# A change to a kernel

A Trainium2 kernel in Tile. Each change is traced through the code before it is run; then its result is given, and at the end why.

## The inputs

The reference program's inputs, by name, type and shape:

~~~text
L0_attn_x: float32 [8, 1024, 256]
L0_attn_w_qkv: float32 [768, 256]
L0_attn_w_proj: float32 [256, 256]
L0_attn_b_proj: float32 [256]
L0_ffn_gate_w: float32 [16, 256]
L0_ffn_gate_b: float32 [16]
L0_ffn_We1: float32 [16, 256, 128]
L0_ffn_be1: float32 [16, 128]
L0_ffn_We2: float32 [16, 128, 256]
L0_ffn_be2: float32 [16, 256]
L0_ffn_We3: float32 [16, 256, 128]
L0_ffn_be3: float32 [16, 128]
L0_ffn_ws1: float32 [256, 256]
L0_ffn_bs1: float32 [256]
L0_ffn_ws2: float32 [256, 256]
L0_ffn_bs2: float32 [256]
L0_ffn_ws3: float32 [256, 256]
L0_ffn_bs3: float32 [256]
~~~

## The kernel

This version passes the check below. Lines that stand in the diff are not repeated here, as marked.

~~~python
from contextlib import ExitStack
# ... lines 2 to 10 stand in the diff
PSUM = bass.MemoryType.PSUM
P = 128
BIG = 3.0e38
LN_EPS = 1e-5
ATTN_EPS = 1.1920928955078125e-07
@with_exitstack
def macaron_kernel(
# ... lines 18 to 31 stand in the diff
    ws3: bass.AP,
    bs2: bass.AP,
    bcol: bass.AP,
    out: bass.AP,
# ... lines 36 to 43 stand in the diff
    TB = 512
    TPB = TB // P
# ... lines 46 to 113 stand in the diff
        out=headmask[:], in_=headmask[:], pattern=[[-HD, P // HD], [0, HD]],
        compare_op=ALU.is_ge, fill=0.0, base=0, channel_multiplier=1,
    )
    nc.gpsimd.affine_select(
        out=headmask[:], in_=headmask[:], pattern=[[HD, P // HD], [0, HD]],
# ... lines 119 to 184 stand in the diff
                nc.tensor.matmul(
                    pg[:, j, :], xnT[:, c, j * P : (j + 1) * P], gwT[:, c, :],
                    start=(c == 0), stop=(c == NC - 1),
                )
        sm = rp.tile([P, NT], F32, tag="sm", name=f"sm_{name}")
        pr = rp.tile([P, NT, E], F32, tag="pr", name=f"pr_{name}")
        nc.vector.tensor_reduce(sm[:], pg[:], axis=AX.X, op=ALU.max)
        nc.vector.tensor_tensor(
            pr[:], pg[:], sm[:].unsqueeze(2).to_broadcast([P, NT, E]), ALU.subtract
        )
        nc.scalar.activation(pr[:], pr[:], AF.Exp)
        nc.vector.tensor_reduce(sm[:], pr[:], axis=AX.X, op=ALU.add)
        nc.vector.reciprocal(sm[:], sm[:])
# ... lines 198 to 204 stand in the diff
        )
        pairs = sc.rearrange("p j (q two) -> p (j q) two", two=2)
        npair = NT * E // 2
        hi = rp.tile([P, npair], F32, tag="hi", name=f"hi_{name}")
        lo = rp.tile([P, npair], F32, tag="lo", name=f"lo_{name}")
        nc.vector.tensor_tensor(hi[:], pairs[:, :, 0], pairs[:, :, 1], ALU.max)
        nc.vector.tensor_tensor(lo[:], pairs[:, :, 0], pairs[:, :, 1], ALU.min)
        hv = hi.rearrange("p (g two) -> p g two", two=2)
        lv = lo.rearrange("p (g two) -> p g two", two=2)
        gs = rp.tile([P, NT, NG], F32, tag="gs", name=f"gs_{name}")
        g2 = rp.tile([P, NT * NG], F32, tag="g2", name=f"g2_{name}")
        l2 = rp.tile([P, NT * NG], F32, tag="l2", name=f"l2_{name}")
        gsv = gs.rearrange("p j g -> p (j g)")
        nc.vector.tensor_tensor(l2[:], lv[:, :, 0], lv[:, :, 1], ALU.max)
        nc.vector.tensor_tensor(g2[:], hv[:, :, 0], hv[:, :, 1], ALU.min)
# ... lines 220 to 427 stand in the diff
    import numpy as _np
    import concourse.bacc as _bacc
    from concourse.bass_utils import run_bass_kernel_spmd as _run
# ... lines 431 to 454 stand in the diff
    arrays, args = {}, []
    for name, v in given.items():
        v = _np.ascontiguousarray(v)
        arrays[f"in_{name}_dram"] = v
        args.append(
            nc.dram_tensor(
                f"in_{name}_dram", v.shape, mybir.dt.from_np(v.dtype), kind="ExternalInput"
            ).ap()
        )
    args.append(nc.dram_tensor("out_0_dram", _SHAPE, F32, kind="ExternalOutput").ap())
    with tile.TileContext(nc) as tc:
        macaron_kernel(tc, *args)
    r = _run(nc, [arrays], core_ids=[0])
    return r.results[0]["out_0_dram"]
~~~

## The check

Each version is built for the chip and then run in the instruction-level simulator with its race detector on. The run must end, and the outputs must be finite and agree with the reference within bounds. A version can fail by a data race, a semaphore race, a deadlock, NaN or inf, wrong values, a read of memory that it has not written, or a refusal by the build. The simulator fills memory that was never written with NaN and refuses most reads of bytes that still belong to an earlier tile. Tile gives a tile its slot at its first write; tiles of one tag take their slots in the order in which the code first writes them, while other ready work may be reordered; a deadlock over slots is found when the kernel is built.

## Change 1, to the kernel above

~~~diff
--- before.py
+++ after.py
@@ -2,9 +2,13 @@
 import concourse.bass as bass
 import concourse.tile as tile
 from concourse import mybir
+from concourse.ap import dram_disjoint_views
 from concourse.masks import make_identity
 from concourse._compat import with_exitstack
 F32 = mybir.dt.float32
+I32 = mybir.dt.int32
+BF16 = mybir.dt.bfloat16
+U32 = mybir.dt.uint32
 AF = mybir.ActivationFunctionType
 ALU = mybir.AluOpType
 AX = mybir.AxisListType
@@ -18,14 +22,13 @@
     ctx: ExitStack,
     tc: tile.TileContext,
     x: bass.AP,
-    w_qkvT: bass.AP,
+    w_qkT: bass.AP,
+    w_v: bass.AP,
     w_projT: bass.AP,
     b_proj: bass.AP,
     gate_wT: bass.AP,
     gate_b: bass.AP,
-    we1: bass.AP,
-    we2: bass.AP,
-    we3: bass.AP,
+    wexp: bass.AP,
     be2: bass.AP,
     ws1: bass.AP,
     ws2: bass.AP,
@@ -36,8 +39,10 @@
 ):
     nc = tc.nc
     B, N, D = x.shape
-    E, _, INTER = we1.shape
+    E = wexp.shape[1]
+    WROW = wexp.shape[2]
     HD = 16
+    H = D // HD
     NT = N // P
     NC = D // P
     NS = ws1.shape[1] // P
@@ -46,68 +51,80 @@
     NB = N // TB
     NG = 4
     EPG = E // NG
-    EQ = 4
-    assert INTER == P and TB % P == 0
+    T = B * N
+    K = 2
+    RB = 256
+    NR = RB // P
+    NBLK = (K * T) // RB + E - 1
+    CAP = T
+    VL = 8
+    NBP = -(-NBLK // VL) * VL
+    MB = T // RB
     const = ctx.enter_context(tc.tile_pool(name="const", bufs=1))
     wp = ctx.enter_context(tc.tile_pool(name="weights", bufs=1))
     xpool = ctx.enter_context(tc.tile_pool(name="xres", bufs=3))
-    xnp = ctx.enter_context(tc.tile_pool(name="xn", bufs=2))
-    fnp = ctx.enter_context(tc.tile_pool(name="ffn", bufs=2))
-    atp = ctx.enter_context(tc.tile_pool(name="attn", bufs=1))
-    zp = ctx.enter_context(tc.tile_pool(name="z", bufs=2))
-    hp = ctx.enter_context(tc.tile_pool(name="h", bufs=4))
-    rp = ctx.enter_context(tc.tile_pool(name="route", bufs=2))
+    big = ctx.enter_context(tc.tile_pool(name="big", bufs=3))
+    mid = ctx.enter_context(tc.tile_pool(name="mid", bufs=3))
+    rp = ctx.enter_context(tc.tile_pool(name="route", bufs=1))
     ps_h = ctx.enter_context(tc.tile_pool(name="ps_h", bufs=2, space=PSUM))
     ps_y = ctx.enter_context(tc.tile_pool(name="ps_y", bufs=2, space=PSUM))
     ps_m = ctx.enter_context(tc.tile_pool(name="ps_m", bufs=2, space=PSUM))
     x_v = x.rearrange("b (p j) d -> b p j d", p=P)
     out_v = out.rearrange("b (p j) d -> b p j d", p=P)
-    def load_x(b):
+    xs_d = tc.dram_tile([E * CAP, D], F32, name="xs_d")
+    ys_d = tc.dram_tile([NBLK * RB, D], F32, name="ys_d")
+    xk_d = [tc.dram_tile([P, NT, D], F32, name=f"xk_{b}") for b in range(B)]
+    xt_d = [tc.dram_tile([P, NC, N], F32, name=f"xt_{b}") for b in range(B)]
+    xs_views = dram_disjoint_views(xs_d, B * NT * K)
+    def load_x(b, src, pieces=1):
         xt = xpool.tile([P, NT, D], F32, tag="x", name=f"x_{b}")
-        nc.sync.dma_start(out=xt[:], in_=x_v[b])
+        n = NT // pieces
+        for i in range(pieces):
+            nc.sync.dma_start(
+                out=xt[:, i * n : (i + 1) * n, :], in_=src[:, i * n : (i + 1) * n, :]
+            )
         return xt
-    xs = {0: load_x(0)}
+    xs = {0: load_x(0, x_v[0], 4)}
     gwT = wp.tile([P, NC, E], F32, name="gwT")
     nc.sync.dma_start(out=gwT[:], in_=gate_wT.rearrange("(c p) e -> p c e", p=P))
     gb = const.tile([P, E], F32, name="gb")
     nc.sync.dma_start(out=gb[:], in_=gate_b.partition_broadcast(P))
-    bc = const.tile([P, 2 * E + 2 * NS], F32, name="bc")
+    bc = const.tile([P, 2 * NS], F32, name="bc")
     nc.sync.dma_start(out=bc[:], in_=bcol)
-    b2 = const.tile([P, D], F32, name="b2")
-    nc.gpsimd.memset(b2[:], 0.0)
-    nc.sync.dma_start(out=b2[0:E, :], in_=be2)
-    nc.sync.dma_start(out=b2[E : E + 1, :], in_=bs2)
-    bpj = const.tile([P, D], F32, name="bpj")
-    nc.sync.dma_start(out=bpj[:], in_=b_proj.partition_broadcast(P))
     ws1_sb = wp.tile([P, NC, NS * P], F32, name="ws1_sb")
     ws3_sb = wp.tile([P, NC, NS * P], F32, name="ws3_sb")
     ws2_sb = wp.tile([P, NS, D], F32, name="ws2_sb")
     nc.scalar.dma_start(out=ws1_sb[:], in_=ws1.rearrange("(c p) i -> p c i", p=P))
     nc.scalar.dma_start(out=ws3_sb[:], in_=ws3.rearrange("(c p) i -> p c i", p=P))
     nc.scalar.dma_start(out=ws2_sb[:], in_=ws2.rearrange("(s p) d -> p s d", p=P))
-    w1_sb, w3_sb, w2_sb = [], [], []
-    for g in range(E // EQ):
-        es = slice(g * EQ, (g + 1) * EQ)
-        for kept, name, src, pat in (
-            (w1_sb, "w1", we1, "e (c p) i -> p e c i"),
-            (w3_sb, "w3", we3, "e (c p) i -> p e c i"),
-            (w2_sb, "w2", we2, "e (c p) d -> p e c d"),
-        ):
-            inner = src.shape[2]
-            t = wp.tile([P, EQ, src.shape[1] // P, inner], F32, name=f"{name}_{g}")
-            nc.scalar.dma_start(out=t[:], in_=src[es].rearrange(pat, p=P))
-            kept.append(t)
-    wqkv_sb = wp.tile([P, NC, 3 * D], F32, name="wqkv_sb")
+    hb2 = const.tile([P, D], F32, name="hb2")
+    nc.sync.dma_start(out=hb2[:], in_=bs2.partition_broadcast(P))
+    nc.vector.tensor_scalar(hb2[:], hb2[:], 0.5, None, ALU.mult)
+    bpj = const.tile([P, D], F32, name="bpj")
+    nc.sync.dma_start(out=bpj[:], in_=b_proj.partition_broadcast(P))
+    xs[1] = load_x(1, x_v[1])
+    wall = wp.tile([P, E, WROW], F32, name="wall")
+    b2all = wp.tile([P, E, D], F32, name="b2all")
+    wqk_sb = wp.tile([P, NC, 2 * D], F32, name="wqk_sb")
+    wv_sb = wp.tile([P, NC, D], F32, name="wv_sb")
     wproj_sb = wp.tile([P, NC, D], F32, name="wproj_sb")
-    nc.sync.dma_start(out=wqkv_sb[:], in_=w_qkvT.rearrange("(c p) f -> p c f", p=P))
-    nc.sync.dma_start(out=wproj_sb[:], in_=w_projT.rearrange("(c p) f -> p c f", p=P))
+    def load_late_weights():
+        for g in range(4):
+            es = slice(g * E // 4, (g + 1) * E // 4)
+            nc.sync.dma_start(out=wall[:, es, :], in_=wexp[:, es, :])
+            nc.sync.dma_start(out=b2all[:, es, :], in_=be2[es].partition_broadcast(P))
+        nc.sync.dma_start(out=wqk_sb[:], in_=w_qkT.rearrange("(c p) f -> p c f", p=P))
+        nc.sync.dma_start(out=wv_sb[:], in_=w_v.rearrange("(c p) f -> p c f", p=P))
+        nc.sync.dma_start(out=wproj_sb[:], in_=w_projT.rearrange("(c p) f -> p c f", p=P))
     ident = const.tile([P, P], F32, name="ident")
     make_identity(nc, ident[:])
     eps_ln = const.tile([P, 1], F32, name="eps_ln")
     nc.gpsimd.memset(eps_ln[:], LN_EPS)
     rev = const.tile([P, E], F32, name="rev")
+    eoff = const.tile([P, E], F32, name="eoff")
     for e in range(E):
         nc.gpsimd.memset(rev[:, e : e + 1], float(E - e))
+        nc.gpsimd.memset(eoff[:, e : e + 1], float(e * CAP))
     headmask = const.tile([P, P // HD, HD], F32, name="headmask")
     nc.gpsimd.memset(headmask[:], 1.0)
     nc.gpsimd.affine_select(
@@ -119,66 +136,88 @@
         compare_op=ALU.is_ge, fill=0.0, base=HD - 1, channel_multiplier=-1,
     )
     mask2d = headmask.rearrange("p h d -> p (h d)")
-    caug = []
-    for i in range(2):
-        t = const.tile([P, NT, P], F32, name=f"caug_{i}")
-        nc.gpsimd.memset(t[:], 0.0)
-        nc.gpsimd.memset(t[:, :, E : E + 1], 1.0)
-        caug.append(t)
-    def layernorm_T(xt, xnT, name):
-        mv = rp.tile([P, NT, 2], F32, tag="mv", name=f"mv_{name}")
+    ones = const.tile([P, P], F32, name="ones")
+    nc.gpsimd.memset(ones[:], 1.0)
+    nlow = const.tile([P, P], F32, name="nlow")
+    nc.gpsimd.memset(nlow[:], -1.0)
+    nc.gpsimd.affine_select(
+        out=nlow[:], in_=nlow[:], pattern=[[-1, P]], compare_op=ALU.is_ge, fill=0.0,
+        base=0, channel_multiplier=1,
+    )
+    scanm = const.tile([P, E, NT], F32, name="scanm")
+    nc.gpsimd.memset(scanm[:], 1.0)
+    nc.gpsimd.memset(scanm[:, :, 0:1], 0.0)
+    iblk = const.tile([P, NBP], F32, name="iblk")
+    nc.gpsimd.iota(
+        iblk[:], pattern=[[1, NBP]], base=0, channel_multiplier=0,
+        allow_small_or_imprecise_dtypes=True,
+    )
+    imb = const.tile([P, MB], F32, name="imb")
+    nc.gpsimd.iota(
+        imb[:], pattern=[[RB, MB]], base=0, channel_multiplier=0,
+        allow_small_or_imprecise_dtypes=True,
+    )
+    def layernorm(xt, name):
+        mv = rp.tile([P, NT, 2], F32, tag="mv", name=f"mv_{name}", bufs=2)
         for j in range(NT):
             st = rp.tile([P, 6], F32, tag="st", name=f"st_{name}_{j}", bufs=4)
             nc.vector.bn_stats(out=st[:], in_=xt[:, j, :])
             nc.vector.bn_aggr(out=mv[:, j, :], in_=st[:])
-            if j == NT // 2 - 1:
-                yield
-        rstd = rp.tile([P, NT], F32, tag="rstd", name=f"rstd_{name}")
+        rstd = rp.tile([P, NT], F32, tag="rstd", name=f"rstd_{name}", bufs=2)
         nc.scalar.activation(rstd[:], mv[:, :, 1], AF.Sqrt, bias=eps_ln[:])
         nc.vector.reciprocal(rstd[:], rstd[:])
-        yield
+        nmr = rp.tile([P, NT], F32, tag="nmr", name=f"nmr_{name}", bufs=2)
+        nc.vector.scalar_tensor_tensor(nmr[:], mv[:, :, 0], -1.0, rstd[:], ALU.mult, ALU.mult)
+        xn = big.tile([P, NT, D], F32, tag="xn", name=f"xn_{name}", bufs=2)
+        for j in range(NT):
+            nc.scalar.activation(
+                xn[:, j, :], xt[:, j, :], AF.Identity, bias=nmr[:, j : j + 1],
+                scale=rstd[:, j : j + 1],
+            )
+        return xn
+    def transposed(xn, name):
+        xnT = big.tile([P, NC, N], F32, tag="xnT", name=f"xnT_{name}", bufs=3)
         for nb in range(NB):
-            xn = xnp.tile([P, TPB, D], F32, tag="xn", name=f"xn_{name}_{nb}")
-            for t in range(TPB):
-                j = nb * TPB + t
-                nc.vector.tensor_scalar(
-                    xn[:, t, :], xt[:, j, :], mv[:, j, 0:1], rstd[:, j : j + 1],
-                    ALU.subtract, ALU.mult,
-                )
             for c in range(NC):
                 pt = ps_m.tile([P, TPB, P], F32, tag="m", name=f"pt_{name}_{nb}_{c}")
                 for t in range(TPB):
-                    nc.tensor.transpose(pt[:, t, :], xn[:, t, c * P : (c + 1) * P], ident[:])
+                    nc.tensor.transpose(
+                        pt[:, t, :], xn[:, nb * TPB + t, c * P : (c + 1) * P], ident[:]
+                    )
                 nc.scalar.copy(
                     xnT[:, c, nb * TB : (nb + 1) * TB], pt.rearrange("p t n -> p (t n)")
                 )
-                yield
-    def pick_first_max(vals, n, name):
+        return xnT
+    def pick_first_max(vals, n, name, oh):
         mx = rp.tile([P, NT], F32, tag=f"mx{n}", name=f"mx_{name}")
         nc.vector.tensor_reduce(mx[:], vals, axis=AX.X, op=ALU.max)
-        oh = rp.tile([P, NT, n], F32, tag=f"oh{n}", name=f"oh_{name}", bufs=3)
-        nc.vector.tensor_tensor(
-            oh[:], vals, mx[:].unsqueeze(2).to_broadcast([P, NT, n]), ALU.is_equal
-        )
-        nc.vector.tensor_tensor(
-            oh[:], oh[:], rev[:, E - n : E].unsqueeze(1).to_broadcast([P, NT, n]), ALU.mult
-        )
-        nc.vector.tensor_reduce(mx[:], oh[:], axis=AX.X, op=ALU.max)
-        nc.vector.tensor_tensor(
-            oh[:], oh[:], mx[:].unsqueeze(2).to_broadcast([P, NT, n]), ALU.is_equal
-        )
-        return oh
-    def pick_top2(vals, n, name):
-        oh1 = pick_first_max(vals[:], n, f"{name}a")
+        nc.vector.tensor_tensor(
+            oh, vals, mx[:].unsqueeze(2).to_broadcast([P, NT, n]), ALU.is_equal
+        )
+        nc.vector.tensor_tensor(
+            oh, oh, rev[:, E - n : E].unsqueeze(1).to_broadcast([P, NT, n]), ALU.mult
+        )
+        nc.vector.tensor_reduce(mx[:], oh, axis=AX.X, op=ALU.max)
+        nc.vector.tensor_tensor(
+            oh, oh, mx[:].unsqueeze(2).to_broadcast([P, NT, n]), ALU.is_equal
+        )
+    def pick_top2(vals, n, name, oh1, oh2):
+        pick_first_max(vals, n, f"{name}a", oh1)
         rest = rp.tile([P, NT, n], F32, tag=f"rest{n}", name=f"rest_{name}")
-        nc.vector.scalar_tensor_tensor(rest[:], oh1[:], -BIG, vals[:], ALU.mult, ALU.add)
-        oh2 = pick_first_max(rest[:], n, f"{name}b")
-        nc.vector.tensor_tensor(oh1[:], oh1[:], oh2[:], ALU.add)
-        return oh1
-    n_prep = [0]
-    def ffn_prepare(xt, name, res):
-        xnT = fnp.tile([P, NC, N], F32, tag="xnT", name=f"xnT_{name}")
-        yield from layernorm_T(xt, xnT, name)
+        nc.vector.scalar_tensor_tensor(rest[:], oh1, -BIG, vals, ALU.mult, ALU.add)
+        pick_first_max(rest[:], n, f"{name}b", oh2)
+    class Route:
+        pass
+    def new_route(which):
+        r = Route()
+        r.oh = rp.tile([P, B * NT, K, E], BF16, tag="oh", name=f"oh_{which}")
+        r.row = rp.tile([P, B * NT, K], F32, tag="row", name=f"row_{which}")
+        r.cw = rp.tile([P, B * NT, K], F32, tag="cw", name=f"cw_{which}", bufs=2)
+        r.base = rp.tile([P, E], F32, tag="base", name=f"base_{which}", bufs=2)
+        nc.gpsimd.tensor_copy(r.base[:], eoff[:])
+        return r
+    def route(r, which, b, xnT):
+        name = f"{which}_{b}"
         pg = ps_m.tile([P, NT, E], F32, tag="m", name=f"pg_{name}")
         for j in range(NT):
             for c in range(NC):
@@ -198,7 +237,6 @@
         nc.vector.tensor_tensor(
             pr[:], pr[:], sm[:].unsqueeze(2).to_broadcast([P, NT, E]), ALU.mult
         )
-        yield
         sc = rp.tile([P, NT, E], F32, tag="sc", name=f"sc_{name}")
         nc.vector.tensor_tensor(
             sc[:], pr[:], gb[:].unsqueeze(1).to_broadcast([P, NT, E]), ALU.add
@@ -220,208 +258,394 @@
         nc.vector.tensor_tensor(g2[:], g2[:], l2[:], ALU.max)
         nc.vector.tensor_tensor(gsv, hv[:, :, 0], hv[:, :, 1], ALU.max)
         nc.vector.tensor_tensor(gsv, gsv, g2[:], ALU.add)
-        keep = pick_top2(gs, NG, f"g_{name}")
-        yield
-        nc.vector.tensor_scalar(keep[:], keep[:], BIG, -BIG, ALU.mult, ALU.add)
+        ka = rp.tile([P, NT, NG], F32, tag="ka", name=f"ka_{name}")
+        kb = rp.tile([P, NT, NG], F32, tag="kb", name=f"kb_{name}")
+        pick_top2(gs[:], NG, f"g_{name}", ka[:], kb[:])
+        nc.vector.tensor_tensor(ka[:], ka[:], kb[:], ALU.add)
+        nc.vector.tensor_scalar(ka[:], ka[:], BIG, -BIG, ALU.mult, ALU.add)
         scv = sc.rearrange("p j (g e) -> p (j g) e", e=EPG)
         nc.vector.tensor_tensor(
             scv, scv,
-            keep.rearrange("p j g -> p (j g)").unsqueeze(2).to_broadcast([P, NT * NG, EPG]),
+            ka.rearrange("p j g -> p (j g)").unsqueeze(2).to_broadcast([P, NT * NG, EPG]),
             ALU.add,
         )
-        top = pick_top2(sc, E, f"e_{name}")
-        yield
-        ca = caug[n_prep[0] % 2]
-        n_prep[0] += 1
-        nc.vector.tensor_tensor(ca[:, :, 0:E], top[:], pr[:], ALU.mult)
-        half = fnp.tile([P, NT, E], F32, tag="half", name=f"half_{name}")
-        nc.vector.tensor_scalar(half[:], ca[:, :, 0:E], 0.5, None, ALU.mult)
-        cT = fnp.tile([P, NT, P], F32, tag="cT", name=f"cT_{name}")
+        js = slice(b * NT, (b + 1) * NT)
+        oh = r.oh[:, js]
+        pick_top2(sc[:], E, f"e_{name}", oh[:, :, 0, :], oh[:, :, 1, :])
+        sel = rp.tile([P, E, NT], F32, tag="sel", name=f"sel_{name}")
+        cum = rp.tile([P, E, NT], F32, tag="cum", name=f"cum_{name}")
+        nc.vector.tensor_tensor(
+            sel.rearrange("p e j -> p j e"), oh[:, :, 0, :], oh[:, :, 1, :], ALU.add
+        )
+        nc.vector.tensor_tensor_scan(
+            cum.rearrange("p e j -> p (e j)"), scanm.rearrange("p e j -> p (e j)"),
+            sel.rearrange("p e j -> p (e j)"), 0.0, ALU.mult, ALU.add,
+        )
+        pr_ = ps_m.tile([P, E * NT + E], F32, tag="m", name=f"prk_{name}")
+        nc.tensor.matmul(
+            pr_[:, 0 : E * NT], nlow[:], sel.rearrange("p e j -> p (e j)"),
+            start=True, stop=False,
+        )
+        nc.tensor.matmul(
+            pr_[:, 0 : E * NT], ones[:], cum.rearrange("p e j -> p (e j)"),
+            start=False, stop=True,
+        )
+        nc.tensor.matmul(
+            pr_[:, E * NT : E * NT + E], ones[:], cum[:, :, NT - 1], start=True, stop=True
+        )
+        rk = rp.tile([P, E, NT], F32, tag="rk", name=f"rk_{name}")
+        nc.vector.tensor_tensor(
+            rk[:], pr_[:, 0 : E * NT].rearrange("p (e j) -> p e j", j=NT),
+            r.base[:].unsqueeze(2).to_broadcast([P, E, NT]), ALU.add,
+        )
+        nc.vector.tensor_tensor(
+            r.base[:], r.base[:], pr_[:, E * NT : E * NT + E], ALU.add
+        )
+        tmp = rp.tile([P, NT, K, E], F32, tag="tmp", name=f"tmp_{name}")
+        nc.vector.tensor_tensor(
+            tmp[:], oh,
+            rk.rearrange("p e j -> p j e").unsqueeze(2).to_broadcast([P, NT, K, E]),
+            ALU.mult,
+        )
+        nc.vector.tensor_reduce(r.row[:, js, :], tmp[:], axis=AX.X, op=ALU.add)
+        rowi = rp.tile([P, NT, K], I32, tag="rowi", name=f"rowi_{name}", bufs=2)
+        nc.vector.tensor_copy(rowi[:], r.row[:, js, :])
+        tmp2 = rp.tile([P, NT, K, E], F32, tag="tmp", name=f"tmp2_{name}")
+        nc.vector.tensor_tensor(
+            tmp2[:], oh, pr[:].unsqueeze(2).to_broadcast([P, NT, K, E]), ALU.mult
+        )
+        nc.vector.tensor_reduce(r.cw[:, js, :], tmp2[:], axis=AX.X, op=ALU.add)
+        nc.vector.tensor_scalar(r.cw[:, js, :], r.cw[:, js, :], 0.5, None, ALU.mult)
+        return rowi
+    def dispatch(b, xn, rowi):
+        for j in range(NT):
+            for k in range(K):
+                v = xs_views[(b * NT + j) * K + k]
+                nc.gpsimd.indirect_dma_start(
+                    out=v[:, :],
+                    out_offset=bass.IndirectOffsetOnAxis(ap=rowi[:, j, k : k + 1], axis=0),
+                    in_=xn[:, j, :], in_offset=None,
+                )
+    def block_map(r, which):
+        cnt = rp.tile([P, E], F32, tag="cnt", name=f"cnt_{which}")
+        nc.vector.tensor_tensor(cnt[:], r.base[:], eoff[:], ALU.subtract)
+        big_ = mid.tile([P, E, MB], F32, tag="u1", bufs=4, name=f"nbt_{which}")
+        nc.vector.tensor_tensor(
+            big_[:], cnt[:].unsqueeze(2).to_broadcast([P, E, MB]),
+            imb[:].unsqueeze(1).to_broadcast([P, E, MB]), ALU.is_gt,
+        )
+        nb_ = rp.tile([P, E], F32, tag="nb", name=f"nb_{which}")
+        nc.vector.tensor_reduce(nb_[:], big_[:], axis=AX.X, op=ALU.add)
+        end = rp.tile([P, E], F32, tag="end", name=f"end_{which}")
+        nc.vector.tensor_tensor_scan(end[:], ones[:, 0:E], nb_[:], 0.0, ALU.mult, ALU.add)
+        cmp_ = big.tile([1, NBP, E], F32, tag="kq", bufs=1, name=f"cmp_{which}")
+        nc.vector.tensor_tensor(
+            cmp_[:], iblk[0:1, :].unsqueeze(2).to_broadcast([1, NBP, E]),
+            end[0:1, :].unsqueeze(1).to_broadcast([1, NBP, E]), ALU.is_ge,
+        )
+        ev = rp.tile([1, NBP], F32, tag="ev", name=f"ev_{which}")
+        rv = rp.tile([1, NBP], F32, tag="rv", name=f"rv_{which}")
+        nc.vector.tensor_reduce(ev[:], cmp_[:], axis=AX.X, op=ALU.add)
+        nc.vector.tensor_tensor(
+            cmp_[:], cmp_[:], nb_[0:1, :].unsqueeze(1).to_broadcast([1, NBP, E]), ALU.mult
+        )
+        nc.vector.tensor_reduce(rv[:], cmp_[:], axis=AX.X, op=ALU.add)
+        nc.vector.tensor_scalar(ev[:], ev[:], float(E - 1), None, ALU.min)
+        nc.vector.tensor_tensor(rv[:], iblk[0:1, :], rv[:], ALU.subtract)
+        nc.vector.tensor_scalar(rv[:], rv[:], float(RB), float(CAP - RB), ALU.mult, ALU.min)
+        r.emap = rp.tile([1, NBP], I32, tag="emap", name=f"emap_{which}", bufs=2)
+        nc.vector.tensor_copy(r.emap[:], ev[:])
+        nc.vector.scalar_tensor_tensor(rv[:], ev[:], float(CAP), rv[:], ALU.mult, ALU.add)
+        r.rmap = rp.tile([1, NBP], I32, tag="rmap", name=f"rmap_{which}", bufs=2)
+        nc.vector.tensor_copy(r.rmap[:], rv[:])
+        shift = rp.tile([P, E], F32, tag="shift", name=f"shift_{which}", bufs=2)
+        nc.vector.tensor_tensor(shift[:], end[:], nb_[:], ALU.subtract)
+        nc.vector.scalar_tensor_tensor(
+            shift[:], shift[:], float(RB), eoff[:], ALU.mult, ALU.subtract
+        )
+        r.shift = shift
+        r.ypos = rp.tile([P, B * NT, K], I32, tag="ypos", name=f"ypos_{which}", bufs=2)
+    def out_rows(r, which, b):
+        js = slice(b * NT, (b + 1) * NT)
+        tmp = rp.tile([P, NT * K, E], F32, tag="tmp", name=f"tmpy_{which}_{b}")
+        nc.vector.tensor_tensor(
+            tmp[:], r.oh[:, js].rearrange("p j k e -> p (j k) e"),
+            r.shift[:].unsqueeze(1).to_broadcast([P, NT * K, E]), ALU.mult,
+        )
+        yp = rp.tile([P, NT * K], F32, tag="yp", name=f"yp_{which}_{b}")
+        nc.vector.tensor_reduce(yp[:], tmp[:], axis=AX.X, op=ALU.add)
+        nc.vector.tensor_tensor(
+            r.ypos[:, js, :].rearrange("p j k -> p (j k)"), yp[:],
+            r.row[:, js, :].rearrange("p j k -> p (j k)"), ALU.add,
+        )
+    def blocks(r, which):
+        evals, rvals = {}, {}
+        st = {}
+        def load(i):
+            if i % VL == 0:
+                _, evals[i // VL] = nc.values_load_multi_w_load_instructions(
+                    r.emap[0:1, i : i + VL], engines=[mybir.EngineType.Pool],
+                    min_val=0, max_val=E - 1,
+                    skip_runtime_bounds_check_because="block_map clamps it",
+                )
+                _, rvals[i // VL] = nc.values_load_multi_w_load_instructions(
+                    r.rmap[0:1, i : i + VL], engines=[mybir.EngineType.SP],
+                    min_val=0, max_val=E * CAP - RB,
+                    skip_runtime_bounds_check_because="block_map clamps it",
+                )
+            ev, rv = evals[i // VL][i % VL], rvals[i // VL][i % VL]
+            xg = mid.tile([P, NR, D], F32, tag="u1", name=f"xg_{which}_{i}", bufs=4)
+            nc.sync.dma_start(
+                out=xg[:], in_=xs_d[bass.ds(rv, RB), :].rearrange("(p s) d -> p s d", s=NR)
+            )
+            wc = big.tile([P, WROW], F32, tag="wc", name=f"wc_{which}_{i}", bufs=2)
+            nc.gpsimd.tensor_copy(wc[:].unsqueeze(1), wall[:, bass.ds(ev, 1), :])
+            b2c = mid.tile([P, D], F32, tag="b2c", name=f"b2c_{which}_{i}", bufs=2)
+            nc.gpsimd.tensor_copy(b2c[:].unsqueeze(1), b2all[:, bass.ds(ev, 1), :])
+            st[i] = (xg, wc, b2c)
+        def first(i):
+            xg, wc, b2c = st[i]
+            pt = ps_m.tile([P, NC, RB], F32, tag="m", name=f"pxg_{which}_{i}")
+            for s in range(NR):
+                for c in range(NC):
+                    nc.tensor.transpose(
+                        pt[:, c, s * P : (s + 1) * P], xg[:, s, c * P : (c + 1) * P], ident[:]
+                    )
+            xgT = mid.tile([P, NC, RB], F32, tag="u2", name=f"xgT_{which}_{i}", bufs=3)
+            nc.scalar.copy(xgT[:], pt[:])
+            p1 = ps_h.tile([P, RB], F32, tag="p1", name=f"q1_{which}_{i}")
+            p3 = ps_h.tile([P, RB], F32, tag="p3", name=f"q3_{which}_{i}")
+            for pt_, o in ((p1, 0), (p3, NC * P)):
+                for c in range(NC):
+                    nc.tensor.matmul(
+                        pt_[:], wc[:, o + c * P : o + (c + 1) * P], xgT[:, c, :],
+                        start=(c == 0), stop=(c == NC - 1),
+                    )
+            h = mid.tile([P, RB], F32, tag="hb", name=f"hb_{which}_{i}", bufs=2)
+            o = 2 * NC * P + D
+            nc.scalar.activation(h[:], p1[:], AF.Silu, bias=wc[:, o : o + 1])
+            nc.vector.scalar_tensor_tensor(
+                h[:], p3[:], wc[:, o + 1 : o + 2], h[:], ALU.add, ALU.mult
+            )
+            st[i] = (h, wc, b2c)
+        def second(i):
+            h, wc, b2c = st.pop(i)
+            py = ps_y.tile([P, NR, D], F32, tag="y", name=f"qy_{which}_{i}")
+            for s in range(NR):
+                nc.tensor.matmul(
+                    py[:, s, :], h[:, s * P : (s + 1) * P],
+                    wc[:, 2 * NC * P : 2 * NC * P + D], start=True, stop=True,
+                )
+            yo = mid.tile([P, NR, D], F32, tag="u3", name=f"yo_{which}_{i}", bufs=2)
+            nc.vector.tensor_tensor(
+                yo[:], py[:], b2c[:].unsqueeze(1).to_broadcast([P, NR, D]), ALU.add
+            )
+            nc.sync.dma_start(
+                out=ys_d[i * RB : (i + 1) * RB, :].rearrange("(p s) d -> p s d", s=NR),
+                in_=yo[:],
+            )
+        for i in range(NBLK):
+            load(i)
+            first(i)
+            if i >= 1:
+                second(i - 1)
+            if i < B:
+                out_rows(r, which, i)
+            yield
+        second(NBLK - 1)
+    def shared_units(xt, xnT, name):
         for nb in range(NB):
-            pt = ps_m.tile([P, TPB, P], F32, tag="m", name=f"pc_{name}_{nb}")
-            for t in range(TPB):
-                nc.tensor.transpose(pt[:, t, :], ca[:, nb * TPB + t, :], ident[:])
-            nc.scalar.copy(cT[:, nb * TPB : (nb + 1) * TPB, :], pt[:])
-            yield
-        res["xnT"], res["half"], res["cT"] = xnT, half, cT
-    def gated(xnT, nb, w1, w3, b1, b3, name):
-        cols = slice(nb * TB, (nb + 1) * TB)
-        p1 = ps_h.tile([P, TB], F32, tag="p1", name=f"p1_{name}")
-        p3 = ps_h.tile([P, TB], F32, tag="p3", name=f"p3_{name}")
-        for pt, w in ((p1, w1), (p3, w3)):
-            for c in range(NC):
-                nc.tensor.matmul(
-                    pt[:], w(c), xnT[:, c, cols], start=(c == 0), stop=(c == NC - 1)
-                )
-        h = hp.tile([P, TB], F32, tag="h", name=f"h_{name}")
-        nc.scalar.activation(h[:], p1[:], AF.Silu, bias=b1)
-        nc.vector.scalar_tensor_tensor(h[:], p3[:], b3, h[:], ALU.add, ALU.mult)
-        return h
-    def shared_unit(xt, r, nb, name):
-        hs = [
-            gated(
-                r["xnT"], nb,
-                lambda c, s=s: ws1_sb[:, c, s * P : (s + 1) * P],
-                lambda c, s=s: ws3_sb[:, c, s * P : (s + 1) * P],
-                bc[:, 2 * E + s : 2 * E + s + 1],
-                bc[:, 2 * E + NS + s : 2 * E + NS + s + 1],
-                f"{name}_s{s}",
-            )
-            for s in range(NS)
-        ]
-        def finish():
+            cols = slice(nb * TB, (nb + 1) * TB)
+            hs = []
+            for s in range(NS):
+                p1 = ps_h.tile([P, TB], F32, tag="p1", name=f"p1_{name}_{nb}_{s}")
+                p3 = ps_h.tile([P, TB], F32, tag="p3", name=f"p3_{name}_{nb}_{s}")
+                for pt, w in ((p1, ws1_sb), (p3, ws3_sb)):
+                    for c in range(NC):
+                        nc.tensor.matmul(
+                            pt[:], w[:, c, s * P : (s + 1) * P], xnT[:, c, cols],
+                            start=(c == 0), stop=(c == NC - 1),
+                        )
+                h = mid.tile([P, TB], F32, tag="u2", name=f"hs_{name}_{nb}_{s}", bufs=3)
+                nc.scalar.activation(h[:], p1[:], AF.Silu, bias=bc[:, s : s + 1])
+                nc.vector.scalar_tensor_tensor(
+                    h[:], p3[:], bc[:, NS + s : NS + s + 1], h[:], ALU.add, ALU.mult
+                )
+                hs.append(h)
+                yield
             for t0 in range(0, TPB, 2):
-                py = ps_y.tile([P, 2, D], F32, tag="y", name=f"py_{name}_{t0}")
+                py = ps_y.tile([P, 2, D], F32, tag="y", name=f"py_{name}_{nb}_{t0}")
                 for t in (t0, t0 + 1):
-                    o = py[:, t - t0, :]
                     for s in range(NS):
                         nc.tensor.matmul(
-                            o, hs[s][:, t * P : (t + 1) * P], ws2_sb[:, s, :],
-                            start=(s == 0), stop=False,
+                            py[:, t - t0, :], hs[s][:, t * P : (t + 1) * P], ws2_sb[:, s, :],
+                            start=(s == 0), stop=(s == NS - 1),
                         )
-                    nc.tensor.matmul(o, r["cT"][:, nb * TPB + t, :], b2[:], start=False, stop=True)
                 j = nb * TPB + t0
                 nc.vector.scalar_tensor_tensor(
                     xt[:, j : j + 2, :], py[:], 0.5, xt[:, j : j + 2, :], ALU.mult, ALU.add
                 )
-        return finish
-    def expert_unit(xt, r, nb, e, name):
-        g, k = e // EQ, e % EQ
-        h = gated(
-            r["xnT"], nb,
-            lambda c: w1_sb[g][:, k, c, :],
-            lambda c: w3_sb[g][:, k, c, :],
-            bc[:, e : e + 1], bc[:, E + e : E + e + 1], name,
-        )
-        def finish():
-            for t0 in range(0, TPB, 2):
-                py = ps_y.tile([P, 2, D], F32, tag="y", name=f"py_{name}_{t0}")
-                for t in (t0, t0 + 1):
-                    nc.tensor.matmul(
-                        py[:, t - t0, :], h[:, t * P : (t + 1) * P], w2_sb[g][:, k, 0, :],
-                        start=True, stop=True,
-                    )
-                for t in (t0, t0 + 1):
-                    j = nb * TPB + t
-                    nc.vector.scalar_tensor_tensor(
-                        xt[:, j, :], py[:, t - t0, :], r["half"][:, j, e : e + 1], xt[:, j, :],
-                        ALU.mult, ALU.add,
-                    )
-        return finish
+                yield
+    def combine(r, which, b, xt):
+        for j in range(NT):
+            g = mid.tile([P, K, D], F32, tag="u1", name=f"g_{which}_{b}_{j}", bufs=4)
+            for k in range(K):
+                nc.gpsimd.indirect_dma_start(
+                    out=g[:, k, :], out_offset=None, in_=ys_d[:, :],
+                    in_offset=bass.IndirectOffsetOnAxis(
+                        ap=r.ypos[:, b * NT + j, k : k + 1], axis=0
+                    ),
+                )
+            for k in range(K):
+                nc.vector.scalar_tensor_tensor(
+                    xt[:, j, :], g[:, k, :], r.cw[:, b * NT + j, k : k + 1], xt[:, j, :],
+                    ALU.mult, ALU.add,
+                )
+            yield
+    def add_bias(xt, bias):
+        nc.gpsimd.tensor_tensor(
+            xt[:], xt[:], bias[:].unsqueeze(1).to_broadcast([P, NT, D]), ALU.add
+        )
     def attention(b, xt):
-        xnT = atp.tile([P, NC, N], F32, tag="axnT", name=f"axnT_{b}")
-        yield from layernorm_T(xt, xnT, f"a{b}")
-        nc.gpsimd.tensor_tensor(
-            xt[:], xt[:], bpj[:].unsqueeze(1).to_broadcast([P, NT, D]), ALU.add
-        )
-        kk = atp.tile([P, NT, D], F32, tag="kk", name=f"kk_{b}")
-        vv = atp.tile([P, NT, NC, P + 2], F32, tag="vv", name=f"vv_{b}")
-        nc.gpsimd.memset(vv[:, :, :, P : P + 2], 1.0)
+        axn = layernorm(xt, f"a{b}")
+        add_bias(xt, bpj)
+        axnT = transposed(axn, f"a{b}")
+        yield
+        kq = big.tile([P, NT, 2 * D], F32, tag="kq", name=f"kq_{b}", bufs=1)
         for j in range(NT):
-            pk = ps_m.tile([P, 2 * D], F32, tag="m", name=f"pk_{b}_{j}")
+            pk = ps_h.tile([P, 2 * D], F32, tag="p1", name=f"pk_{b}_{j}")
             for c in range(NC):
                 nc.tensor.matmul(
-                    pk[:], xnT[:, c, j * P : (j + 1) * P], wqkv_sb[:, c, D : 3 * D],
+                    pk[:], axnT[:, c, j * P : (j + 1) * P], wqk_sb[:, c, :],
                     start=(c == 0), stop=(c == NC - 1),
                 )
-            nc.scalar.activation(kk[:, j, :], pk[:, 0:D], AF.Relu)
-            nc.scalar.copy(
-                vv[:, j, :, 0:P], pk[:, D : 2 * D].rearrange("p (c d) -> p c d", d=P)
-            )
+            nc.scalar.activation(kq[:, j, :], pk[:], AF.Relu)
             yield
-        qT = atp.tile([P, NC, N], F32, tag="qT", name=f"qT_{b}")
-        for c2 in range(NC):
-            for nb in range(NB):
-                pq = ps_m.tile([P, TB], F32, tag="m", name=f"pq_{b}_{c2}_{nb}")
-                for c in range(NC):
-                    nc.tensor.matmul(
-                        pq[:], wqkv_sb[:, c, c2 * P : (c2 + 1) * P],
-                        xnT[:, c, nb * TB : (nb + 1) * TB],
-                        start=(c == 0), stop=(c == NC - 1),
-                    )
-                nc.scalar.activation(qT[:, c2, nb * TB : (nb + 1) * TB], pq[:], AF.Relu)
-                yield
-        cm = atp.tile([P, NC, P], F32, tag="cm", name=f"cm_{b}")
-        km = atp.tile([P, NC, P], F32, tag="km", name=f"km_{b}")
-        ks = atp.tile([P, NC], F32, tag="ks", name=f"ks_{b}")
+        ks = mid.tile([P, D], F32, tag="b2c", name=f"ks_{b}", bufs=2)
+        nc.vector.tensor_reduce(
+            ks[:], kq[:, :, D : 2 * D].rearrange("p j d -> p d j"), axis=AX.X, op=ALU.add
+        )
+        pks = ps_y.tile([P, D], F32, tag="y", name=f"pks_{b}")
+        nc.tensor.matmul(pks[:], ones[:], ks[:], start=True, stop=True)
+        ksb = mid.tile([P, D], F32, tag="b2c", name=f"ksb_{b}", bufs=2)
+        nc.scalar.copy(ksb[:], pks[:])
+        gs = big.tile([P, NC, D], F32, tag="wc", name=f"gsum_{b}", bufs=2)
         for c in range(NC):
-            pc = ps_m.tile([P, P + 2], F32, tag="m", name=f"pcx_{b}_{c}")
+            pgs = ps_h.tile([P, D], F32, tag="p3", name=f"pgs_{b}_{c}")
             for j in range(NT):
                 nc.tensor.matmul(
-                    pc[:], kk[:, j, c * P : (c + 1) * P], vv[:, j, c, :],
+                    pgs[:], axn[:, j, c * P : (c + 1) * P], kq[:, j, D : 2 * D],
                     start=(j == 0), stop=(j == NT - 1),
                 )
-            nc.vector.tensor_tensor(cm[:, c, :], pc[:, 0:P], mask2d, ALU.mult)
-            nc.vector.tensor_copy(ks[:, c : c + 1], pc[:, P : P + 1])
-            nc.vector.tensor_scalar(km[:, c, :], mask2d, ks[:, c : c + 1], None, ALU.mult)
+            nc.scalar.copy(gs[:, c, :], pgs[:])
             yield
-        oT = atp.tile([P, NC, N], F32, tag="oT", name=f"oT_{b}")
-        for nb in range(NB):
+        den = rp.tile([P, NT, H], F32, tag="den", name=f"den_{b}")
+        qs = big.tile([P, NT, D], F32, tag="xn", name=f"qs_{b}", bufs=2)
+        nc.vector.tensor_tensor(
+            qs[:], kq[:, :, 0:D], ksb[:].unsqueeze(1).to_broadcast([P, NT, D]), ALU.mult
+        )
+        nc.vector.tensor_reduce(
+            den[:], qs.rearrange("p j (h d) -> p j h d", d=HD), axis=AX.X, op=ALU.add
+        )
+        nc.vector.tensor_scalar(den[:], den[:], ATTN_EPS, None, ALU.add)
+        nc.vector.reciprocal(den[:], den[:])
+        nc.vector.tensor_tensor(
+            qs.rearrange("p j (h d) -> p (j h) d", d=HD),
+            kq[:, :, 0:D].rearrange("p j (h d) -> p j h d", d=HD),
+            den[:].unsqueeze(3).to_broadcast([P, NT, H, HD]), ALU.mult,
+        )
+        cm = mid.tile([P, NC, P], F32, tag="hb", name=f"cm_{b}", bufs=2)
+        for c2 in range(NC):
+            pcx = ps_h.tile([P, P], F32, tag="p3", name=f"pcx_{b}_{c2}")
             for c in range(NC):
-                cols = slice(nb * TB, (nb + 1) * TB)
-                pd = ps_m.tile([P, TB], F32, tag="m", name=f"pd_{b}_{c}_{nb}")
-                nc.tensor.matmul(pd[:], km[:, c, :], qT[:, c, cols], start=True, stop=True)
-                z = zp.tile([P, TB], F32, tag="z", name=f"z_{b}_{c}_{nb}")
-                nc.vector.tensor_scalar(z[:], pd[:], ATTN_EPS, None, ALU.add)
-                nc.vector.reciprocal(z[:], z[:])
-                po = ps_m.tile([P, TB], F32, tag="m", name=f"po_{b}_{c}_{nb}")
-                nc.tensor.matmul(po[:], cm[:, c, :], qT[:, c, cols], start=True, stop=True)
-                nc.vector.tensor_tensor(oT[:, c, cols], po[:], z[:], ALU.mult)
-                yield
+                nc.tensor.matmul(
+                    pcx[:], wv_sb[:, c, c2 * P : (c2 + 1) * P],
+                    gs[:, c, c2 * P : (c2 + 1) * P], start=(c == 0), stop=(c == NC - 1),
+                )
+            nc.vector.tensor_tensor(cm[:, c2, :], pcx[:], mask2d, ALU.mult)
+        mm = big.tile([P, NC, D], F32, tag="wc", name=f"mm_{b}", bufs=2)
+        for c2 in range(NC):
+            pm = ps_y.tile([P, D], F32, tag="y", name=f"pm_{b}_{c2}")
+            nc.tensor.matmul(pm[:], cm[:, c2, :], wproj_sb[:, c2, :], start=True, stop=True)
+            nc.scalar.copy(mm[:, c2, :], pm[:])
+        yield
+        qT = transposed(qs, f"q{b}")
+        yield
         for j in range(0, NT, 2):
-            pp = ps_m.tile([P, 2, D], F32, tag="m", name=f"pp_{b}_{j}")
+            pp = ps_y.tile([P, 2, D], F32, tag="y", name=f"pp_{b}_{j}")
             for t in range(2):
                 for c in range(NC):
                     nc.tensor.matmul(
-                        pp[:, t, :], oT[:, c, (j + t) * P : (j + t + 1) * P], wproj_sb[:, c, :],
+                        pp[:, t, :], qT[:, c, (j + t) * P : (j + t + 1) * P], mm[:, c, :],
                         start=(c == 0), stop=(c == NC - 1),
                     )
             nc.vector.tensor_tensor(xt[:, j : j + 2, :], pp[:], xt[:, j : j + 2, :], ALU.add)
             yield
-    ready = {}
-    pending = [None]
-    def flush():
-        if pending[0] is not None:
-            pending[0]()
-            pending[0] = None
-    def experts(b, which, beside, steps):
-        r, xt = ready.pop((b, which)), xs[b]
-        for nb in range(NB):
-            for e in range(-1, E):
-                name = f"f{which}_{b}_{nb}_{e + 1}"
-                if e < 0:
-                    fin = shared_unit(xt, r, nb, name)
-                else:
-                    fin = expert_unit(xt, r, nb, e, name)
-                flush()
-                pending[0] = fin
-                for _ in range(steps):
-                    next(beside, None)
-        for _ in beside:
-            pass
-    def first_prepare(b):
-        ready[b, 0] = r = {}
-        yield from ffn_prepare(xs[b], f"p0_{b}", r)
+    def prepare(r, which, b, res):
+        xt = xs[b]
+        xn = layernorm(xt, f"f{which}_{b}")
+        add_bias(xt, hb2)
+        yield
+        xnT = transposed(xn, f"f{which}_{b}")
+        res[b] = xnT
+        yield
+        rowi = route(r, which, b, xnT)
+        yield
+        dispatch(b, xn, rowi)
+        yield
+    def run(*gens):
+        live = list(gens)
+        while live:
+            for g in list(live):
+                if next(g, StopIteration) is StopIteration:
+                    live.remove(g)
+    LATE = 2
+    xnTs = {}
+    r0 = new_route(0)
+    run(prepare(r0, 0, 0, xnTs))
+    load_late_weights()
+    for b in range(B):
+        gens = []
+        if b + 2 < B:
+            xs[b + 2] = load_x(b + 2, x_v[b + 2])
+        if b + 1 < B:
+            gens.append(prepare(r0, 0, b + 1, xnTs))
+        if b < B - LATE:
+            gens.append(shared_units(xs[b], xnTs.pop(b), f"s0_{b}"))
+        run(*gens)
+        if b < B - LATE:
+            nc.sync.dma_start(out=xk_d[b][:], in_=xs.pop(b)[:])
+    block_map(r0, 0)
+    run(shared_units(xs[B - 2], xnTs.pop(B - 2), f"s0_{B - 2}"))
+    nc.sync.dma_start(out=xk_d[B - 2][:], in_=xs.pop(B - 2)[:])
+    run(blocks(r0, 0))
+    late = shared_units(xs[B - 1], xnTs.pop(B - 1), f"s0_{B - 1}")
+    r1 = new_route(1)
     def middle(b):
+        yield from combine(r0, 0, b, xs[b])
         yield from attention(b, xs[b])
-        ready[b, 1] = r = {}
-        yield from ffn_prepare(xs[b], f"p1_{b}", r)
-    xs[1] = load_x(1)
-    for _ in first_prepare(0):
-        pass
-    experts(0, 0, first_prepare(1), 1)
+        yield from prepare(r1, 1, b, xnTs)
+        if b < B - 1:
+            nc.sync.dma_start(out=xk_d[b][:], in_=xs.pop(b)[:])
+            nc.sync.dma_start(out=xt_d[b][:], in_=xnTs.pop(b)[:])
+    xs[0] = load_x(0, xk_d[0])
     for b in range(B):
-        if b + 2 < B:
-            xs[b + 2] = load_x(b + 2)
-        if b + 1 < B:
-            experts(b + 1, 0, middle(b), 2)
-        if b + 2 < B:
-            experts(b, 1, first_prepare(b + 2), 1)
-        elif b + 1 < B:
-            experts(b, 1, middle(b + 1), 2)
-        else:
-            experts(b, 1, iter(()), 1)
-        flush()
+        if b + 1 < B - 1:
+            xs[b + 1] = load_x(b + 1, xk_d[b + 1])
+        run(middle(b), *([late] if b == 0 else []))
+    block_map(r1, 1)
+    run(shared_units(xs[B - 1], xnTs.pop(B - 1), f"s1_{B - 1}"))
+    run(blocks(r1, 1))
+    order = [B - 1, *range(B - 1)]
+    for n, b in enumerate(order):
+        gens = []
+        if b < B - 1:
+            xs[b] = load_x(b, xk_d[b])
+            xnT = big.tile([P, NC, N], F32, tag="xnT", name=f"xnTr_{b}", bufs=3)
+            nc.sync.dma_start(out=xnT[:], in_=xt_d[b][:])
+            gens.append(shared_units(xs[b], xnT, f"s1_{b}"))
+        gens.append(combine(r1, 1, b, xs[b]))
+        run(*gens)
         nc.sync.dma_start(out=out_v[b], in_=xs.pop(b)[:])
 _SHAPE = (8, 1024, 256)
 def kernel(**inputs):
@@ -431,24 +655,31 @@
     a = {k: _np.asarray(v) for k, v in inputs.items()}
     f = lambda n: a["L0_ffn_" + n]
     E, NS = f("be1").shape[0], f("bs1").shape[0] // P
-    bcol = _np.concatenate(
-        [f("be1").T, f("be3").T, f("bs1").reshape(NS, P).T, f("bs3").reshape(NS, P).T], axis=1
+    D = f("We1").shape[1]
+    by_chunk = lambda w: w.reshape(E, D // P, P, P).transpose(2, 0, 1, 3).reshape(P, E, -1)
+    wexp = _np.concatenate(
+        [
+            by_chunk(f("We1")), by_chunk(f("We3")), f("We2").transpose(1, 0, 2),
+            f("be1").T[:, :, None], f("be3").T[:, :, None],
+        ],
+        axis=2,
     )
+    bcol = _np.concatenate([f("bs1").reshape(NS, P).T, f("bs3").reshape(NS, P).T], axis=1)
+    w_qkv = a["L0_attn_w_qkv"]
     given = {
         "x": a["L0_attn_x"],
-        "w_qkvT": a["L0_attn_w_qkv"].T,
+        "w_qkT": w_qkv[: 2 * D].T,
+        "w_v": w_qkv[2 * D :].T,
         "w_projT": a["L0_attn_w_proj"].T,
         "b_proj": a["L0_attn_b_proj"],
         "gate_wT": f("gate_w").T,
         "gate_b": f("gate_b"),
-        "we1": f("We1"),
-        "we2": f("We2"),
-        "we3": f("We3"),
+        "wexp": wexp,
         "be2": f("be2"),
         "ws1": f("ws1"),
         "ws2": f("ws2"),
         "ws3": f("ws3"),
-        "bs2": f("bs2").reshape(1, -1),
+        "bs2": f("bs2"),
         "bcol": bcol,
     }
     nc = _bacc.Bacc("TRN2", target_bir_lowering=False, num_devices=1)
~~~

### Trace

1. The diff in order.
- Imports: adds `dram_disjoint_views` and the I32, BF16 and U32 dtypes.
- Arguments: `w_qkT`, `w_v`, and a packed `wexp` with `WROW`.
- Constants: `K=2`, `RB=256`, `NBLK`, `CAP=T`, `VL`, `MB`. Pools become `big`, `mid` and `route`.
- DRAM tiles: `xs_d`, `ys_d`, `xk_d`, `xt_d`, plus 128 views of `xs_d`.
- Loads: weights reordered, with `load_late_weights`. New constants `eoff`, `ones`, `nlow`, `scanm`, `iblk`, `imb`.
- `layernorm` and `transposed` are split. Top-2 writes bf16 one-hots.
- New: `route`, `dispatch`, `block_map`, `out_rows`, `blocks`, `combine`.
- Rewritten: `shared_units`, `attention`, the main schedule and the host packing.

2. Shapes. B=8, N=1024, D=256, so T=8192, NT=8, NC=2, NB=2. The pair reductions with NG=4 need EPG=4, so E=16. INTER is 128, so WROW = 256+256+256+2 = 770, and `o = 2*NC*P + D` = 768 is the be1 column. NBLK = 64+15 = 79, NBP = 80, MB = 32. NS is not printed as a number. NS=2, since `ws1.shape[1] // P` is 256 // 128.

3. Does SBUF still fit? Bytes per partition:
- const 5312.
- weights 80128: `wall` 49280, `b2all` 16384, shared 6144, attention 8192, gate 128.
- xres 24576.
- big: xn 16384, xnT 24576, kq 16384, wc 2×3104, together 63552.
- mid: u1 8192, b2c 2048, u2 6144, hb 2048, u3 4096, together 22528.
- route: about 15584, of which bf16 `oh` is 4096.

The total is 211680 against about 208 KiB, the usable size the Trainium skill's SBUF page gives. It fits by about 1,200 bytes. PSUM: p1 and p3 take 2 each, y 2, m 2, so 8 banks. The largest tiles are 2048 bytes.

4. Is the rank unique, so that the disjoint views are truthful? `nlow` keeps -1 where row k >= column m, so its product is minus the sum of sel over k >= m. `ones` times `cum` gives the inclusive count through slot j over all partitions. Their sum is all earlier slots plus lower partitions in slot j: zero-based and unique. `scanm` zero at j=0 resets the scan for each expert. For j=0, p=0 the rank is 0. The last rank is total-1. `base` then adds the total, starting from e*8192. Values stay below 2^24. The third matmul has start=True in the same bank, but the first group is already complete and columns 128:144 are disjoint; clearing bits leaves data alone.

5. Do bf16 one-hots lose anything? They hold 0, 1 or rev values up to 16, all exact. Reductions from them go to fp32. Masked groups sit at -BIG, and eight experts in kept groups remain, so two finite maxima exist. `-BIG` times 1 plus a score stays finite.

6. Block map. `cnt > 256*m` over m=0..31 gives ceil(cnt/256). The sum over experts is at most 79. For block 0, ev counts finished experts and rv is the local block. For trailing blocks ev=16 becomes 15 and rv is limited to 7936, giving at most 130816 = E*CAP-RB, the declared bound. `shift` = start*256 - e*8192, so `ypos` falls inside ys_d. `i : i+8` ends at 80, inside emap. Loads and stores both use `(p s)`, so rows agree.

7. Slots of `xres` (3). First loop, b=0: 0, 1 and 2 live. At b=5 `load_x(7)` follows the store of x_4, so 5, 6, 7. Later x_7, x_b and x_{b+1} make three; at b=6 no further load. The store of x_{b-1} to `xk_d` precedes each reuse. No cycle.

8. `xnT` (3 slots). In the middle phase, xnT_7 is held by `late`; axnT and qT are the others, and the fourth first write is xnT of `f1_0`. `late` has 2×(2+2)=8 steps and combine also has 8, so late's readers are written first. At b=7 nothing is stranded. `u2` holds two `hs` out of 3. `xn`: axn, qs, then prepare's xn after axn is read.

9. `blocks`: load(i), first(i), second(i-1). At i=0 one wc; at i=40, 39 and 40 live; at i=78, 77 and 78. wc, b2c and hb have 2 slots, and i-2 is finished. `oh` has one slot: route 1 writes it after `out_rows` of route 0 ended at i=7 of the earlier pass.

10. DRAM order. Blocks read `xs_d` after 128 view writes; route 1's views overwrite after those reads. Both go through one DRAM tile, and Tile orders accesses by history, so writes precede reads provided views remain attached to their tile. `dram_disjoint_views` is left out here. `ys_d` is rewritten in pass 2 only after pass-1 combines read it. A DMA queue alone would not order this, which the Trainium skill's DMA page warns of; the tile dependencies must.

11. Are unwritten rows read? 79×256 = 20224 rows are read, but only 16384 are dispatched, so at least 3840 row reads in pass 0 are of filler. Where does filler go? A row is one partition of `xg`. It passes through the PE transpose to one column of xgT, then one column of h, one row of py, one row of ys_d. `ypos` names only dispatched rows, so combine never gathers it. The open points are whether the transpose moves a NaN without mixing (the skill gives it as a mode, also written as `in.T @ identity`) and whether filler on the way is tolerated. This remains a real risk, with no printed line that zeroes xs_d.

12. Attention algebra. kq is relu(q), relu(k). `gs` = axnᵀk; wvᵀ·gs restricted by mask2d gives vᵀk blocks. mm folds in wproj, and qs is q over (q·ksum+eps). ks is summed over j, then over partitions by `ones`. The bias is added after layernorm read xt. Correct.

13. Operand oddity: the normalising multiply writes `p (j h) d` = [128,128,16] while its inputs are [128,8,16,16]. Counts and element order agree: 2048 each, and input strides merge to two or three free dims. Whether the builder compares shapes is not shown. Other new operands: GpSimd touches no PSUM, and each VectorE op has at most one PSUM input.

14. hb2 (0.5·bs2) is added once per FFN, after layernorm. cw is halved and b2c is inside yo, so be2 is scaled by the combine weight as before. xk_d is first stored after all `s0` units of that batch and the bias.

15. Weighing. Arithmetic, slots, banks and index bounds close. The riskiest new access is the read of `xs_d[bass.ds(rv, RB), :]` with undispatched rows; what confines it is the row-wise path and `ypos` naming only written rows. Remaining doubts are filler NaN being refused and the shape difference of step 13. The forecast is a pass with moderate confidence.

Verdict before the run: it passes the check (chance of passing: 60 in 100).

### Result

The version produced NaN or inf.

~~~text
NonfiniteError: xs_d_84 has 49408 nan elements, 75.390625%
~~~

## Trying a fix

Step 11 found this. The message's 49408 elements are 193 rows of 256, and 75.390625% makes the whole 65536, one `RB` by `D` block: the `xg` load read 63 filled rows and 193 never written. `xs_d` needs finite filler before dispatch.

~~~diff
--- before.py
+++ after.py
@@ -137,4 +137,11 @@
     )
     mask2d = headmask.rearrange("p h d -> p (h d)")
+    zrow = big.tile([P, 2 * NT, D], F32, tag="kq", name="zrow", bufs=1)
+    nc.gpsimd.memset(zrow[:], 0.0)
+    for z in range(E * CAP // (2 * N)):
+        nc.sync.dma_start(
+            out=xs_d[z * 2 * N : (z + 1) * 2 * N, :].rearrange("(p s) d -> p s d", p=P),
+            in_=zrow[:],
+        )
     ones = const.tile([P, P], F32, name="ones")
     nc.gpsimd.memset(ones[:], 1.0)
~~~

Sixty-four stores of 2048 rows cover all 131072 rows, so every block read is finite; pass 1 meets only zeros or old finite rows. `zrow` fills the 16384-byte `kq` slot before `cmp_` needs it, so no space is added. The risk is the order between these parent writes and the scatters through `xs_views`, which Tile must track, and faults hidden in later phases such as the combine. Chance of passing: 77 in 100.

The patched version passed the check.

The run confirms that finite filler in `xs_d` is enough for the whole check; it was not made on a chip. The patch cures the fault. All 131072 rows are zeroed though `blocks` makes 20224 row reads in each pass, and the scatters must wait for those stores. In pass 1, "only zeros or old finite rows" holds for filler; its own dispatched rows are read too.

## Why change 1 failed

The rule is in the check's text: never-written memory holds NaN, and a version fails by NaN or by a read of memory that it has not written. Where a result ends up does not excuse the read. Before the change the experts ran over all tokens from SBUF tiles filled in full, with no row scatter into DRAM and no fixed block to overrun.

Filler rows are never named by `ypos`, so finite leftovers would do no harm on a chip. For NaN leftovers the transpose decides: the Trainium skill's TensorE page writes it as `in.T @ identity`, and as a plain product a NaN times zero would spread to the other columns. Harm from leftover NaN is open, not run.

The trace in hindsight. Step 11 reached the place and called it a real risk, yet step 15 let "the row-wise path" and `ypos` outweigh it. The check's own text already decides the case: once an expert's count in pass 0 is not a multiple of 256, its last block reads unwritten rows on every schedule. The count of "at least 3840" filler reads does not follow from 20224 - 16384, because trailing blocks can read written rows of expert 15 again.

Step 11's "A row is one partition of `xg`" is loose: NR = 2 rows share a partition. The shape doubt of step 13 was no fault: the patched version keeps those lines and passes.

To carry over. When a change scatters a data-dependent number of rows into a DRAM buffer and reads it back in fixed blocks, compare rows written with rows read. A block read that takes in an unwritten tail fails this check even if its results are never gathered.
